# A change to a kernel

A Trainium2 kernel in Tile. Each change is traced through the code before it is run; then its result is given, and at the end why.

## The inputs

The reference program's inputs, by name, type and shape:

~~~text
L0_attn_a_batch: float32 [2, 2048, 256]
L0_attn_a_W_qkv: float32 [256, 768]
L0_attn_a_u_qkv: float32 [768]
L0_attn_a_sigma_qkv: float32 [1]
L0_attn_a_W_proj: float32 [256, 256]
L0_attn_a_u_proj: float32 [256]
L0_attn_a_sigma_proj: float32 [1]
L0_attn_b_W1: float32 [256, 256]
L0_attn_b_b1: float32 [256]
L0_attn_b_W2: float32 [16, 256]
L0_attn_b_b2: float32 [16]
L0_attn_b_W3: float32 [16, 256]
L0_attn_b_b3: float32 [16]
L0_attn_b_A: float32 [256, 16]
L0_ffn_gate_w: float32 [8, 256]
L0_ffn_gate_b: float32 [8]
L0_ffn_w1: float32 [8, 256, 256]
L0_ffn_b1: float32 [8, 256]
L0_ffn_w3: float32 [8, 256, 256]
L0_ffn_b3: float32 [8, 256]
L0_ffn_w2: float32 [8, 256, 256]
L0_ffn_b2: float32 [8, 256]
L0_ffn_ws1: float32 [512, 256]
L0_ffn_bs1: float32 [512]
L0_ffn_ws3: float32 [512, 256]
L0_ffn_bs3: float32 [512]
L0_ffn_ws2: float32 [256, 512]
L0_ffn_bs2: float32 [256]
~~~

## The kernel

This version passes the check below. Parts that the changes do not touch are left out, as marked.

~~~python
from contextlib import ExitStack
import concourse.bass as bass
import concourse.tile as tile
from concourse import mybir
from concourse._compat import with_exitstack
from concourse.masks import make_identity
F32 = mybir.dt.float32
BF16 = mybir.dt.bfloat16
I32 = mybir.dt.int32
AF = mybir.ActivationFunctionType
ALU = mybir.AluOpType
AX = mybir.AxisListType
PSUM = bass.MemoryType.PSUM
P = 128
D = 256
B = 2
N = 2048
H = 16
HD = 16
NG = 4
CH = 512
NB = CH // P
NCH = N // CH
TC = B * NCH
E = 8
TOPK = 2
SH = 512
NS = 16
NZ = D + 2 * NS
EPS = 1e-5
MASKED = -1e30
BLK = N // P
EB = (TOPK * N + E * (P - 1)) // P
WE = 3 * 2 * D
BE = 3 * D
XTS = 3
XNS = 4
FW = 8
WORDS = -(-EB // FW)
QTS = 6
KTS = NG * (NCH + 1)
LOW = -3e38
LAG = 3
# ... lines 44 to 67 left out
):
    nc = tc.nc
    const = ctx.enter_context(tc.tile_pool(name="const", bufs=1))
    small = ctx.enter_context(tc.tile_pool(name="small", bufs=3))
    X = []
    for c in range(TC):
        t = const.tile([P, NB, D], F32, tag=f"x{c}", name=f"x{c}")
        X.append(t)
    def load_x(c):
        return X[c], x[c * CH:(c + 1) * CH, :].rearrange("(n p) d -> p n d", p=P)
    for c in range(2):
        nc.sync.dma_start(*load_x(c))
    ident = const.tile([P, P], F32, tag="ident", name="ident")
    make_identity(nc, ident)
    nhalf = const.tile([P, NB], F32, tag="nhalf", name="nhalf")
    nc.gpsimd.memset(nhalf, -0.5)
    def stat_steps(xc, nm, halves=False):
        st = small.tile([P, NB, 6], F32, tag="lnst", name=f"lnst_{nm}")
        mv = small.tile([P, NB, 2], F32, tag="lnmv", name=f"lnmv_{nm}")
        ve = small.tile([P, NB], F32, tag="lnve", name=f"lnve_{nm}")
        rs = small.tile([P, NB], F32, tag="lnrs", name=f"lnrs_{nm}")
        for i in range(NB):
            nc.vector.bn_stats(st[:, i, :], xc[:, i, :])
            nc.vector.bn_aggr(mv[:, i, :], st[:, i, :])
            if i == 1 and halves:
                yield 1
        nc.vector.tensor_scalar_add(ve, mv[:, :, 1], EPS)
# ... lines 95 to 97 left out
    def norm_steps(xc, xn, nm, stats=None, eng=None):
        mv, rs = stats or (yield from stat_steps(xc, nm))
        for i in range(NB):
            (eng or nc.vector).tensor_scalar(
                xn[:, i, :], xc[:, i, :], mv[:, i, 0:1], rs[:, i:i + 1], ALU.subtract, ALU.mult
            )
        yield 1
    def flip_steps(xn, xT, bank, nm):
        for d in range(2):
            ps = bank(f"flip_{nm}_{d}")
            for i in range(NB):
                nc.tensor.transpose(
                    ps[:, i * P:(i + 1) * P], xn[:, i, d * P:(d + 1) * P], ident
                )
            nc.scalar.copy(xT[:, d, :], ps)
            yield 1
    XS = [tc.dram_tile([EB * P, D], F32, name=f"xs{b}") for b in range(B)]
    YS = [tc.dram_tile([EB * P, D], F32, name=f"ys{b}") for b in range(B)]
    with tc.tile_pool(name="aw", bufs=1) as aw, ExitStack() as aw_ctx:
        maskq = aw.tile([P, CH], F32, tag="maskq", name="maskq")
# ... lines 118 to 122 left out
        junk = aw.tile([P, CH], BF16, tag="junk", name="junk")
        zeros = aw.tile([P, D], F32, tag="zeros", name="zeros")
        nc.gpsimd.memset(zeros, 0.0)
        later = [load_x(c) for c in range(2, TC)]
        later += [
            (t.rearrange("(p r) d -> p r d", p=P)[:, r, :], zeros) for t in XS for r in range(EB)
        ]
        heads = ident.rearrange("p (j r) -> p j r", r=32)
        kbias = aw.tile([P, 1], F32, tag="kbias", name="kbias")
        nc.vector.reduce_sum(kbias, heads[:, :, HD], axis=AX.X)
        qsel = aw.tile([P, 1], F32, tag="qsel", name="qsel")
        nc.vector.reduce_sum(qsel, heads[:, :, 0:HD], axis=AX.XY)
        nc.vector.tensor_scalar(qsel, qsel, HD ** -0.5, None, ALU.mult)
        nmax = []
        for i in range(2):
            t = aw.tile([P, NB, 32], F32, tag=f"nmax{i}", name=f"nmax{i}")
            nc.gpsimd.memset(t, 0.0)
            nmax.append(t)
        KT = []
        for i in range(KTS):
            t = aw.tile([P, CH], F32, tag=f"kT{i}", name=f"kT{i}")
            KT.append(t)
        V = []
        for c in range(NCH):
            t = aw.tile([P, NB, H, 32], F32, tag=f"v{c}", name=f"v{c}")
            V.append(t)
        ptp = aw_ctx.enter_context(tc.tile_pool(name="ptp", bufs=6))
        def wide(nm):
            return ptp.tile([P, 2, CH], F32, tag="pt", name=nm).rearrange("p a n -> p (a n)")
        def load_w(w_d, u_d, s_d, cols, nm):
            w = aw.tile([P, 2, cols], F32, tag=f"w_{nm}", name=f"w_{nm}")
            nc.scalar.dma_start(w, w_d.rearrange("(c p) n -> p c n", p=P))
            if cols > D:
                u = wide(f"u_{nm}")[:, 0:cols]
            else:
                u = aw.tile([P, cols], F32, tag="u", name=f"u_{nm}")
            nc.scalar.dma_start(u, u_d.partition_broadcast(P))
            sp = aw.tile([P, 1], F32, tag=f"sp_{nm}", name=f"sp_{nm}")
            nc.scalar.dma_start(sp, s_d.rearrange("a b -> (a b)").partition_broadcast(P))
            return w, u, sp
        loaded = load_w(wqkv, uqkv, sqkv, 3 * D, "qkv")
        w_qkv = loaded[0]
        ones = aw.tile([P, P], F32, tag="ones", name="ones")
        nc.gpsimd.memset(ones, 1.0)
        def spectral(w, u, sp, cols, nm, bank):
            n = cols // P
            v = aw.tile([P, 2], F32, tag=f"v_{nm}", name=f"v_{nm}")
            for c in range(2):
                nc.vector.tensor_tensor_reduce(
                    wide(f"t_{nm}_{c}")[:, 0:cols], w[:, c, :], u, 1.0, 0.0, ALU.mult, ALU.add, v[:, c:c + 1]
                )
            ps = bank(f"psr_{nm}")
# ... lines 175 to 180 left out
            r = aw.tile([P, n], F32, tag=f"r_{nm}", name=f"r_{nm}")
            nc.vector.tensor_copy(r, ps[:, 0:n])
            s = aw.tile([P, 2], F32, tag=f"s_{nm}", name=f"s_{nm}")
# ... lines 184 to 189 left out
            f = aw.tile([P, 1], F32, tag=f"f_{nm}", name=f"f_{nm}")
            ru = aw.tile([P, 1], F32, tag=f"ru_{nm}", name=f"ru_{nm}")
# ... lines 192 to 198 left out
        with ExitStack() as ac:
            xnp = ac.enter_context(tc.tile_pool(name="xnp", bufs=1))
            xtp = ac.enter_context(tc.tile_pool(name="xtp", bufs=3))
            skp = ac.enter_context(tc.tile_pool(name="skp", bufs=2))
            qtp = ac.enter_context(tc.tile_pool(name="qtp", bufs=QTS))
            oap = ac.enter_context(tc.tile_pool(name="oap", bufs=2))
            otp = ac.enter_context(tc.tile_pool(name="otp", bufs=2))
            okp = ac.enter_context(tc.tile_pool(name="okp", bufs=1))
            ps_st = ac.enter_context(tc.tile_pool(name="ps_st", bufs=2, space=PSUM))
            ps_m = ac.enter_context(tc.tile_pool(name="ps_m", bufs=4, space=PSUM))
# ... lines 209 to 211 left out
            LAST = (1, 0)
            def bank(nm):
                return ps_m.tile([P, CH], F32, tag="mm", name=nm)
            def prepare(b, c, g):
                if g == 0:
                    xn = xnp.tile([P, NB, D], F32, tag="xn", name=f"xna_{b}_{c}")
                    yield from norm_steps(
                        X[b * NCH + c], xn, f"a{b}_{c}", stats.pop((b, c)), nc.gpsimd
                    )
                    t = xnT[b, c] = xtp.tile([P, 2, CH], F32, tag="xnT", name=f"xnTa_{b}_{c}")
# ... lines 222 to 229 left out
                qT[b, g, c] = qtp.tile(
                    [P, CH], F32, tag=f"qT{g}" if held else "qT", name=f"qT_{b}_{g}_{c}",
                    bufs=1 if held else QTS,
                )
                nc.scalar.activation(qT[b, g, c], ps, AF.Identity, scale=factors["q"])
                sk = skp.tile([P, CH], F32, tag="sk", name=f"sk_{b}_{g}_{c}")
# ... lines 236 to 244 left out
            def make_v(b, c, i):
# ... lines 246 to 253 left out
                nc.vector.tensor_scalar(
                    V[c][:, i:i + 2].rearrange("p n h r -> p (n h) r")[:, :, 0:HD],
                    ps.rearrange("p (n d) -> p n d", d=HD), factors["k"], None, ALU.mult,
                )
            class Maxima:
                def __init__(self, b, c, g):
                    self.unit, self.q = (b, c, g), qT[b, g, c]
                    self.part = small.tile(
                        [P, NB, 4, NCH], F32, tag="part", name=f"part_{b}_{g}_{c}"
                    )
                    self.full = [(kc, i) for kc in range(c) for i in range(NB)] + [(c, NB - 1)]
                    self.diag = [(c, i) for i in reversed(range(NB - 1))]
                    self.left = len(self.full) + len(self.diag)
                def pick(self, n):
                    self.left -= 1
                    for k, (_, i) in enumerate(self.diag):
                        if (i + 1) * P == n:
                            return self.diag.pop(k)
                    return self.full.pop(0) if self.full else self.diag.pop(0)
                def step(self, kc, i, j0):
                    b, c, g = self.unit
                    last = kc == c
                    n = (i + 1) * P if last else CH
                    pair = []
                    for j in range(j0, j0 + 2):
# ... lines 279 to 285 left out
                    for j, ps in pair:
                        m = self.part[:, i, j, kc:kc + 1]
                        if last:
                            nc.vector.tensor_tensor_reduce(
                                junk[:, :n], ps[:, :n], maskq[:, CH - n:], 1.0, LOW,
                                ALU.add, ALU.max, m,
                            )
                        else:
                            nc.vector.reduce_max(m, ps[:, :n], axis=AX.X)
            def shift(b, c, g, part, t):
                nc.vector.tensor_reduce(
                    t[:, :, 0:4], part[:, :, :, 0:c + 1], AX.X, ALU.max, negate=True
                )
                tt = small.tile([P, NB * 32], F32, tag="nmt", name=f"nmt_{b}_{g}_{c}", bufs=2)
                nc.vector.transpose(tt, t.rearrange("p n r -> p (n r)"))
                rows = qT[b, g, c][HD::32, :].rearrange("j (n a t) -> j n a t", a=4, t=32)
                for a in range(4):
                    nc.sync.dma_start(
                        rows[:, :, a, :],
                        tt[32 * a:32 * a + 4, :].rearrange("j (n t) -> j n t", t=32),
                    )
            acc = {}
            def softmaxes(b, c, g):
                q = qT[b, g, c]
                for n, kb in enumerate([*range(NB * c, NB * (c + 1)), *range(NB * c)]):
                    diag = kb >= NB * c
                    off = (kb - NB * c) * P if diag else 0
                    ks = slice((kb % NB) * P, (kb % NB + 1) * P)
                    k = kT[b, g, kb // NB]
                    pts = []
                    for h in range(2):
                        st = ps_st.tile([P, 2, CH], F32, tag="st", name=f"st_{b}_{g}_{c}_{kb}_{h}")
# ... lines 318 to 322 left out
                        pt = ptp.tile([P, 2, CH], F32, tag="pt", name=f"pt_{b}_{g}_{c}_{kb}_{h}")
# ... lines 324 to 332 left out
            def values(b, c, g, n, kb, off, pts):
# ... lines 334 to 339 left out
                if n == 0:
                    acc[b, c, g] = oap.tile([P, CH], F32, tag="oa", name=f"oa_{b}_{g}_{c}")
                    nc.scalar.copy(acc[b, c, g], o)
                else:
                    t = oap.tile([P, CH], F32, tag="op", name=f"op_{b}_{g}_{c}_{kb}", bufs=2)
                    nc.scalar.copy(t[:, off:], o[:, off:])
                    a = acc[b, c, g]
                    nc.gpsimd.tensor_tensor(a[:, off:], a[:, off:], t[:, off:], ALU.add)
            def finish(b, c, g):
                ot = acc.pop((b, c, g))
                ps = bank(f"pso_{b}_{g}_{c}")
                for i in range(NB):
                    nc.tensor.transpose(ps[:, i * P:(i + 1) * P], ot[:, i * P:(i + 1) * P], ident)
                pv = ps.rearrange("p (m r) -> p m r", r=32)
                rc = small.tile([P, NB * 4], F32, tag="rc", name=f"rc_{b}_{g}_{c}")
                nc.vector.reciprocal(rc, pv[:, :, HD])
                if g == 0:
                    otok[b, c] = okp.tile([P, NB, NG, 4 * HD], F32, tag="otok", name=f"otok_{b}_{c}")
                nc.vector.tensor_tensor(
                    otok[b, c][:, :, g, :].rearrange("p n (j d) -> p n j d", d=HD),
                    pv[:, :, 0:HD].rearrange("p (n j) d -> p n j d", j=4),
                    rc.rearrange("p (n j) -> p n j", j=4).unsqueeze(3).to_broadcast([P, NB, 4, HD]),
                    ALU.mult,
                )
            def project(b, c, i, box):
                if i not in box:
# ... lines 366 to 373 left out
                    box[i] = otp.tile([P, CH], F32, tag="oT", name=f"oT_{b}_{c}_{i}")
# ... lines 375 to 377 left out
                for k in range(2):
                    for d in range(2):
# ... lines 380 to 383 left out
                        )
                xs = X[b * NCH + c][:, i:i + 2, :].rearrange("p n d -> p (n d)")
                nc.vector.scalar_tensor_tensor(xs, pj, factors["p"], xs, ALU.mult, ALU.add)
            units = [(b, c, g) for b in range(B) for c in order[b] for g in range(NG)]
            def preparations(n):
                todo = [units[n + 1]] if n + 1 < len(units) else []
                todo = [u for u in todo if u[:2] != LAST]
                if units[n][:2] == (0, NCH - 1):
                    todo.append((*LAST, units[n][2]))
                return (
                    (s for u in todo for s in prepare(*u)),
                    sum(4 if u[2] == 0 else 1 for u in todo),
                )
            ahead = {}
            for n in range(len(units)):
                for u in ([units[n + 1]] if n + 1 < len(units) else []) + [
                    (*LAST, units[n][2])
                ] * (units[n][:2] == (0, NCH - 1)):
                    if u[2] == 0 and (u[:2] != LAST or n < NG * NCH):
                        ahead[n - 2] = u[:2]
            def statistics(b, c):
                stats[b, c] = yield from stat_steps(X[b * NCH + c], f"a{b}_{c}", True)
            def make_vs(b, c):
                todo = [(b, c, 0), (b, c, 2)] if (b, c) != LAST else []
                if b == LAST[0] and c == order[b][0]:
                    todo += [(*LAST, 0), (*LAST, 2)]
                for k, v in enumerate(todo):
                    after(k + 1, make_v, *v)
            tick = [0]
            due = []
            def after(k, fn, *args):
                due.append((tick[0] + k, fn, args))
            def proceed():
                tick[0] += 1
                now = [d for d in due if d[0] <= tick[0]]
                due[:] = [d for d in due if d[0] > tick[0]]
                for _, fn, args in now:
                    fn(*args)
            def count(c):
                return NB * (c + 1)
# ... lines 424 to 429 left out
            for _ in range(3):
                next(first)
            f = factors["k"] = spectral(*loaded, 3 * D, "qkv", bank)
            factors["q"] = aw.tile([P, 1], F32, tag="fq", name="fq")
# ... lines 434 to 440 left out
            coming, steps, stat = iter(()), 0, iter(())
            while na < len(units) or due or behind:
                cols, n_m = CH, CH
                run_a = na < len(units) and ready.get(na, tick[0] + 1) <= tick[0]
                run_m = nm < len(units) and nm - na < QTS - 1
                if run_a:
                    u = units[na]
                    if sm is None:
                        sm = softmaxes(*u)
                        left_a = count(u[1])
                        if u[2] == 0 and u[0] == 1:
                            make_vs(u[0], u[1])
                    done = count(u[1]) - left_a
                    cols = CH - done * P if done < NB else CH
                if run_m:
                    w = units[nm]
                    if mx is None:
                        for _ in coming:
                            pass
# ... lines 460 to 463 left out
                        if nm in ahead:
                            stat = statistics(*ahead[nm])
                        if w[2] == 0 and w[0] == 0:
                            after(mx.left - 1, make_v, w[0], w[1], 0)
                            after(mx.left, make_v, w[0], w[1], 2)
                    kc, i = mx.pick(cols)
                    n_m = (i + 1) * P if kc == w[1] else CH
                for h in range(2):
                    if run_a:
                        got = next(sm)
                    if run_m:
                        mx.step(kc, i, 2 - 2 * h)
                if behind:
                    values(*behind)
                    behind = None
                if run_a:
                    behind = (*u, *got)
                    left_a -= 1
                    if not left_a:
                        sm, na = None, na + 1
                        after(4, finish, *u)
# ... lines 485 to 488 left out
                if run_m:
                    small_set = n_m <= 256 or not run_a
                    if steps and (small_set or steps == 4 or mx.left <= steps + 1):
                        next(coming, None)
                        steps -= 1
                    elif small_set:
                        next(stat, None)
                    if nm == 1 and not mx.left:
                        factors["p"] = spectral(*loaded, D, "proj", bank)
                    if later:
                        nc.sync.dma_start(*later.pop(0))
                    if not mx.left:
                        shift(*w, mx.part, nmax[nm % 2])
                        ready[nm] = tick[0] + LAG
                        mx, nm = None, nm + 1
                proceed()
    fw = ctx.enter_context(tc.tile_pool(name="fw", bufs=1))
    cw = ctx.enter_context(tc.tile_pool(name="cw", bufs=1))
    ew = ctx.enter_context(tc.tile_pool(name="ew", bufs=3))
    rw = ctx.enter_context(tc.tile_pool(name="rw", bufs=2))
    ps_ab = ctx.enter_context(tc.tile_pool(name="ps_ab", bufs=4, space=PSUM))
    ps_y = ctx.enter_context(tc.tile_pool(name="ps_y", bufs=2, space=PSUM))
    ps_x = ctx.enter_context(tc.tile_pool(name="ps_x", bufs=2, space=PSUM))
    ctx.enter_context(tc.manual_schedule())
    def weight(src, shape, nm, eng):
        t = fw.tile(shape, F32, tag=nm, name=nm)
        eng.dma_start(t, src)
        return t
    def row(src, n, nm, eng):
        t = fw.tile([P, n], F32, tag=nm, name=nm)
        eng.dma_start(t, src.partition_broadcast(P))
        return t
# ... lines 521 to 526 left out
    bs2_s = row(bs2, D, "bs2", nc.sync)
    ws2_s = weight(ws2, [P, 4, D], "ws2", nc.sync)
    we_s = fw.tile([P, E * WE], F32, tag="we", name="we")
    for e in range(E):
# ... lines 531 to 534 left out
    before = fw.tile([P, E, E], F32, tag="before", name="before")
# ... lines 536 to 540 left out
    tri = fw.tile([P, P], BF16, tag="tri", name="tri")
# ... lines 542 to 546 left out
    one = fw.tile([P, P], BF16, tag="one", name="one")
    nc.gpsimd.memset(one, 1.0)
    level = fw.tile([P, TOPK, E], F32, tag="level", name="level")
# ... lines 550 to 552 left out
    zero = fw.tile([P, E * BLK], BF16, tag="zero", name="zero")
    nc.gpsimd.memset(zero, 0.0)
    fill = fw.tile([P, E, BLK], F32, tag="fill", name="fill")
    for k in range(BLK):
        nc.gpsimd.memset(fill[:, :, k:k + 1], float(P * k))
    slot_j = fw.tile([1, WORDS * FW, E], F32, tag="slot_j", name="slot_j")
    for j in range(WORDS * FW):
        nc.gpsimd.memset(slot_j[:, j, :], float(j))
    place = fw.tile([1, WORDS, FW], F32, tag="place", name="place")
    for j in range(FW):
        nc.gpsimd.memset(place[:, :, j:j + 1], float(8 ** j))
    between = fw.tile([1, 1], F32, tag="between", name="between")
    def side_bank(nm):
        return ps_x.tile([P, CH], F32, tag="px", name=nm)
    scores, picks, sel, slots, gates, words = {}, {}, {}, {}, {}, {}
    xhat, xhatT = {}, {}
    live, held = [0], [0]
    added, mixed, sorted_, placed, joined, ran = set(), set(), set(), set(), set(), set()
    def feature_major(nm):
        while live[0] >= XTS:
            yield None
        live[0] += 1
        return cw.tile([P, 2, CH], F32, tag="xT", name=f"xT_{nm}", bufs=XTS)
    def token_major(nm):
        while held[0] >= XNS:
            yield None
        held[0] += 1
        return cw.tile([P, NB, D], F32, tag="xn", name=f"xn_{nm}", bufs=XNS)
    def normed(xc, xn, nm):
        st = small.tile([P, NB, 6], F32, tag="lnst", name=f"lnst_{nm}")
        mv = small.tile([P, NB, 2], F32, tag="lnmv", name=f"lnmv_{nm}")
        ve = small.tile([P, NB], F32, tag="lnve", name=f"lnve_{nm}")
        rs = small.tile([P, NB], F32, tag="lnrs", name=f"lnrs_{nm}")
# ... lines 586 to 593 left out
        for i in range(NB):
            nc.vector.tensor_scalar(
                xn[:, i, :], xc[:, i, :], mv[:, i, 0:1], rs[:, i:i + 1], ALU.subtract, ALU.mult
            )
            if i % 2:
                yield (0.8, 0, 0, 0)
    def flipped(xn, xT, nm):
        for d in range(2):
            ps = side_bank(f"flip_{nm}_{d}")
            for i in range(NB):
                nc.tensor.transpose(
                    ps[:, i * P:(i + 1) * P], xn[:, i, d * P:(d + 1) * P], ident
                )
            nc.scalar.copy(xT[:, d, :], ps)
            yield (0, 0.6, 0.45, 0)
    def route(f, c):
        b, q = divmod(c, NCH)
        nm = f"{f}_{c}"
        while f == 1 and c not in mixed:
            yield None
        if q == 0:
            scores[f, b] = rw.tile([P, BLK, E], F32, tag="lg", name=f"lg_{f}_{b}", bufs=1)
            picks[f, b] = rw.tile([P, TOPK, BLK, E], F32, tag="pick", name=f"pick_{f}_{b}", bufs=1)
            sel[f, b] = rw.tile([P, E, BLK], BF16, tag="sel", name=f"sel_{f}_{b}", bufs=1)
# ... lines 618 to 621 left out
        nc.gpsimd.tensor_tensor(
            X[c], X[c], bs2_s.unsqueeze(1).to_broadcast([P, NB, D]), ALU.add
        )
        xT = yield from feature_major(f"f{nm}")
        yield from flipped(xn, xT, f"f{nm}")
        xhatT[f, c] = xT
        ps = side_bank(f"psl_{nm}")
# ... lines 629 to 635 left out
        nc.vector.tensor_tensor(
            lg, ps[:, :NB * E].rearrange("p (n e) -> p n e", e=E),
            gb_s.unsqueeze(1).to_broadcast([P, NB, E]), ALU.add,
        )
        yield (0.2, 0, 1.2, 0)
        ge = small.tile([P, NB, E, E], F32, tag="ge", name=f"ge_{nm}", bufs=2)
# ... lines 642 to 645 left out
        nc.vector.tensor_tensor(
            ge, ge, before.unsqueeze(1).to_broadcast([P, NB, E, E]), ALU.mult
        )
        yield (0.8, 0, 0, 0)
        up = small.tile([P, NB, E], F32, tag="rup", name=f"rup_{nm}", bufs=2)
        dn = small.tile([P, NB, E], F32, tag="rdn", name=f"rdn_{nm}", bufs=2)
# ... lines 652 to 661 left out
        nc.vector.tensor_tensor(
            sel[f, b][:, :, blk].rearrange("p e n -> p n e"), pk[:, 0, blk, :], pk[:, 1, blk, :],
            ALU.add,
        )
        yield (0.6, 0, 0, 0)
    def sort(f, b):
        nm = f"{f}_{b}"
        s = sel[f, b].rearrange("p e n -> p (e n)")
        run = rw.tile([P, E * BLK], BF16, tag="run", name=f"run_{nm}", bufs=1)
        nc.vector.tensor_tensor_scan(run, s, zero, 0.0, ALU.add, ALU.add)
        nc.vector.tensor_tensor(run, run, s, ALU.subtract)
        yield (0.8, 0, 0, 0)
        ps = side_bank(f"psr_{nm}")
# ... lines 675 to 681 left out
        u = rw.tile([P, E + 1], F32, tag="u", name=f"u_{nm}", bufs=1)
# ... lines 683 to 685 left out
        cnt = rw.tile([P, E], F32, tag="cnt", name=f"cnt_{nm}", bufs=1)
        nc.vector.tensor_tensor(cnt, u[:, 1:], u[:, 0:E], ALU.subtract)
        over = rw.tile([P, E, BLK], F32, tag="over", name=f"over_{nm}", bufs=1)
# ... lines 689 to 691 left out
        nbl = rw.tile([P, E], F32, tag="nbl", name=f"nbl_{nm}", bufs=1)
        nc.vector.reduce_sum(nbl, over, axis=AX.X)
        ex = rw.tile([P, E, E], F32, tag="ex", name=f"ex_{nm}", bufs=1)
        nc.vector.tensor_tensor(ex, before, nbl.unsqueeze(1).to_broadcast([P, E, E]), ALU.mult)
        yield (0.8, 0, 0, 0)
        base = rw.tile([P, E], F32, tag="base", name=f"base_{nm}", bufs=1)
        nc.vector.reduce_sum(base, ex, axis=AX.X)
        sh = rw.tile([P, E], F32, tag="sh", name=f"sh_{nm}", bufs=1)
        nc.vector.scalar_tensor_tensor(sh, base, float(P), u[:, 0:E], ALU.mult, ALU.subtract)
        pos = rw.tile([P, E, BLK], F32, tag="pos", name=f"pos_{nm}", bufs=1)
        nc.vector.tensor_tensor(
            pos, ps[:, 0:n].rearrange("p (e n) -> p e n", e=E),
            sh.unsqueeze(2).to_broadcast([P, E, BLK]), ALU.add,
        )
        yield (0.7, 0, 0, 0)
        at = rw.tile([P, TOPK, BLK], F32, tag="at", name=f"at_{nm}", bufs=1)
        pr = rw.tile([P, BLK, E], F32, tag="pr", name=f"pr_{nm}", bufs=1)
        slots[f, b] = rw.tile([P, TOPK, BLK], I32, tag="slot", name=f"slot_{nm}")
        for k in range(TOPK):
            nc.vector.tensor_tensor(
                pr, picks[f, b][:, k], pos.rearrange("p e n -> p n e"), ALU.mult
            )
            nc.vector.reduce_sum(at[:, k, :], pr, axis=AX.X)
        nc.vector.tensor_copy(slots[f, b], at)
        sorted_.add((f, b))
        yield (1.2, 0, 0, 0)
        nc.vector.tensor_tensor(base, base, nbl, ALU.add)
        past = rw.tile([1, WORDS * FW, E], F32, tag="past", name=f"past_{nm}", bufs=1)
        nc.vector.tensor_tensor(
            past, slot_j, base[0:1].unsqueeze(1).to_broadcast([1, WORDS * FW, E]), ALU.is_ge
        )
        who = rw.tile([1, WORDS, FW], F32, tag="who", name=f"who_{nm}", bufs=1)
        nc.vector.reduce_sum(who.rearrange("p w j -> p (w j)"), past, axis=AX.X)
        yield (1.0, 0, 0, 0)
        nc.vector.scalar_tensor_tensor(who, who, float(E - 1), place, ALU.min, ALU.mult)
        wf = rw.tile([1, WORDS], F32, tag="wf", name=f"wf_{nm}", bufs=1)
        nc.vector.reduce_sum(wf, who, axis=AX.X)
        words[f, b] = rw.tile([1, WORDS], I32, tag="words", name=f"words_{nm}")
        nc.vector.tensor_copy(words[f, b], wf)
        yield (0.5, 0, 0, 0)
    def weigh(f, b):
        nm = f"{f}_{b}"
        lg = scores[f, b]
        m = rw.tile([P, BLK], F32, tag="m", name=f"m_{nm}", bufs=1)
# ... lines 736 to 741 left out
        g = gates[f, b] = rw.tile([P, TOPK, BLK], F32, tag="gate", name=f"gate_{nm}")
        pr = rw.tile([P, BLK, E], F32, tag="prg", name=f"prg_{nm}", bufs=1)
        for k in range(TOPK):
            nc.vector.tensor_tensor(pr, picks[f, b][:, k], lg, ALU.mult)
            nc.vector.reduce_sum(g[:, k, :], pr, axis=AX.X)
        nc.vector.tensor_tensor(g, g, m.unsqueeze(1).to_broadcast([P, TOPK, BLK]), ALU.mult)
        yield (1.5, 0, 0, 0)
    def scatter(f, b):
        while (f, b) not in sorted_:
            yield None
        for c in range(NCH):
            for i in range(NB):
                for k in range(TOPK):
                    n = c * NB + i
                    ins = nc.gpsimd.indirect_dma_start(
                        out=XS[b], out_offset=bass.IndirectOffsetOnAxis(
                            ap=slots[f, b][:, k, n:n + 1], axis=0
                        ),
                        in_=xhat[f, b * NCH + c][:, i, :], in_offset=None,
                    )
                    tc.declare_no_dep(ins.ins, group=f"sc{f}_{b}", reason="the slots differ")
                    tc.add_to_no_dep_group(f"sc{f}_{b}", ins.ins)
                    nc.gpsimd.memset(between, 0.0)
                    yield (0, 0, 0, 1.35)
            held[0] -= 1
        for _ in range(2):
            yield (0, 0, 0, 1.0)
        placed.add((f, b))
    def combine(f, c):
        b, q = divmod(c, NCH)
        while (f, b) not in ran:
            yield None
        got = {}
        for i in range(NB + 2):
            if i < NB:
                n = q * NB + i
                for k in range(TOPK):
                    y = ew.tile([P, D], F32, tag="yg", name=f"yg_{f}_{c}_{i}_{k}", bufs=5)
                    nc.gpsimd.indirect_dma_start(
                        out=y, out_offset=None, in_=YS[b],
                        in_offset=bass.IndirectOffsetOnAxis(
                            ap=slots[f, b][:, k, n:n + 1], axis=0
                        ),
                    )
                    got[i, k] = y
                    yield (0, 0, 0, 1.3)
            elif q == NCH - 1:
                yield (0, 0, 0, 1.5)
            if i > 1:
                n = q * NB + i - 2
                for k in range(TOPK):
                    nc.vector.scalar_tensor_tensor(
                        X[c][:, i - 2, :], got.pop((i - 2, k)), gates[f, b][:, k, n:n + 1],
                        X[c][:, i - 2, :], ALU.mult, ALU.add,
                    )
                yield (0.85, 0, 0, 0)
        if f == 0:
            joined.add(c)
            return
        while (f, c) not in added:
            yield None
        nc.sync.dma_start(
            out[c * CH:(c + 1) * CH, :].rearrange("(n p) d -> p n d", p=P), X[c]
        )
    def mixer(c):
        while c not in joined or (0, c) not in added:
            yield None
        xc = X[c]
# ... lines 810 to 813 left out
        z = cw.tile([P, NB, NZ], F32, tag="z", name=f"z_{c}")
        for i in range(NB):
# ... lines 816 to 822 left out
            yield (0.5, 0, 1.0, 0)
        live[0] -= 1
        zz = z[:, :, 0:D]
        t = cw.tile([P, NB, D], F32, tag="spt", name=f"spt_{c}")
        u = cw.tile([P, NB, D], F32, tag="spu", name=f"spu_{c}")
# ... lines 828 to 833 left out
        bcm = small.tile([P, NB, NS], F32, tag="bcm", name=f"bcm_{c}", bufs=2)
        bc = small.tile([P, NB], F32, tag="bc", name=f"bc_{c}", bufs=2)
# ... lines 836 to 842 left out
        yield (0, 0, 0, 2.5)
        nc.vector.scalar_tensor_tensor(u, zz, 0.0, u, ALU.max, ALU.add)
        yield (1.2, 0, 0, 0)
        nc.gpsimd.tensor_tensor(xn, xn, u, ALU.mult)
        yield (0, 0, 0, 2.5)
        for i in range(NB):
            nc.vector.scalar_tensor_tensor(
                xc[:, i, :], xn[:, i, :], bc[:, i:i + 1], xc[:, i, :], ALU.mult, ALU.add
            )
            if i % 2:
                if i == NB - 1:
                    mixed.add(c)
                    held[0] -= 1
                yield (0.85, 0, 0, 0)
    def shared(f, c):
        nm = f"{f}_{c}"
        xT = xhatT.pop((f, c))
        h = []
        for i in range(4):
            cs = slice(i * P, (i + 1) * P)
            t = cw.tile([P, CH], F32, tag="hsh", name=f"hsh_{nm}_{i}", bufs=4)
            for w, side in ((ws1_s, 0), (ws3_s, 1)):
                ps = ps_ab.tile([P, CH], F32, tag="ab", name=f"s{side}_{nm}_{i}")
                for d in range(2):
                    nc.tensor.matmul(ps, w[:, d, cs], xT[:, d, :], start=d == 0, stop=d == 1)
                if not side:
                    nc.scalar.activation(t, ps, AF.Silu, bias=bs1_s[:, i:i + 1])
                    yield (0, 0.7, 1.72, 0)
                else:
                    nc.vector.scalar_tensor_tensor(
                        t, ps, bs3_s[:, i:i + 1], t, ALU.add, ALU.mult
                    )
                    if i == 3:
                        live[0] -= 1
                    yield (0.75, 0, 1.72, 0)
            h.append(t)
        ps = [
            ps_y.tile([P, 2, D], F32, tag="py", name=f"sy_{nm}_{i}") for i in range(NB // 2)
        ]
        for k in range(2):
            for d in range(4):
                for i in (k, k + 2):
                    nc.tensor.matmul(
                        ps[i // 2][:, k, :], h[d][:, i * P:(i + 1) * P], ws2_s[:, d, :],
                        start=d == 0, stop=d == 3,
                    )
                if k == 0 or d < 3:
                    yield (0, 0, 0.86, 0)
        for i in range(NB // 2):
            xs = X[c][:, 2 * i:2 * i + 2, :]
            nc.vector.tensor_add(xs, xs, ps[i])
        added.add((f, c))
        yield (1.4, 0, 0.86, 0)
    def routed(f, b):
        xs, turned, h, reg = {}, {}, {}, {}
        nm = f"{f}_{b}"
        ws = {
            e: [
                nc.values_load(
                    words[f, b][0:1, w:w + 1], engines=[e], min_val=0, max_val=8 ** FW - 1,
                    skip_runtime_bounds_check_because="words of eight experts",
                )
                for w in range(WORDS)
            ]
            for e in (mybir.EngineType.PE, mybir.EngineType.DVE)
        }
        def expert(j, eng):
            return (ws[eng][j // FW] >> (3 * (j % FW))) & (E - 1)
        def load(j):
            if j < EB:
                xs[j] = ew.tile([P, D], F32, tag="xs", name=f"xs_{nm}_{j}", bufs=4)
                nc.sync.dma_start(xs[j], XS[b][j * P:(j + 1) * P, :])
        def turn(i):
            halves = [t for t in ((h.pop(i, None), 0), (xs.pop(i + 3, None), 1)) if t[0] is not None]
            if not halves:
                return
            ps = ps_ab.tile([P, 2, D], F32, tag="ab", name=f"tr_{nm}_{i}")
            for t, k in halves:
                for d in range(2):
                    nc.tensor.transpose(
                        ps[:, k, d * P:(d + 1) * P], t[:, d * P:(d + 1) * P], ident
                    )
            turned[i] = ew.tile([P, 2, D], F32, tag="turned", name=f"turned_{nm}_{i}", bufs=3)
            a, z = halves[0][1], halves[-1][1] + 1
            nc.scalar.copy(turned[i][:, a:z, :], ps[:, a:z, :])
        def up(j):
            if j >= EB:
                return
            v = expert(j, mybir.EngineType.PE) * WE
            o = expert(j, mybir.EngineType.DVE) * BE
            ps = ps_ab.tile([P, CH], F32, tag="ab", name=f"eu_{nm}_{j}")
            t = turned[j - 3]
            for d in range(2):
                nc.tensor.matmul(
                    ps, t[:, 1, d * P:(d + 1) * P], we_s[:, bass.ds(v + d * CH, CH)],
                    start=d == 0, stop=d == 1,
                )
            a = ew.tile([P, CH], F32, tag="ea", name=f"ea_{nm}_{j}", bufs=2)
            nc.vector.tensor_add(a, ps, be_s[:, bass.ds(o, CH)])
            t = ew.tile([P, D], F32, tag="es", name=f"es_{nm}_{j}", bufs=2)
            nc.scalar.activation(t, a[:, 0:D], AF.Silu)
            h[j] = (t, a)
        def gate(j):
            if j < EB:
                t, a = h[j]
                nc.vector.tensor_tensor(t, t, a[:, D:], ALU.mult)
                h[j] = t
        def down(j):
            if j < 0:
                return
            v = expert(j, mybir.EngineType.PE) * WE
            o = expert(j, mybir.EngineType.DVE) * BE
            ps = ps_y.tile([P, CH], F32, tag="py", name=f"ed_{nm}_{j}")
            t = turned[j]
            for d in range(2):
                nc.tensor.matmul(
                    ps[:, 0:D], t[:, 0, d * P:(d + 1) * P],
                    we_s[:, bass.ds(v + 2 * CH + d * D, D)],
                    start=d == 0, stop=d == 1,
                )
            y = ew.tile([P, D], F32, tag="ey", name=f"ey_{nm}_{j}", bufs=2)
            nc.vector.tensor_add(y, ps[:, 0:D], be_s[:, bass.ds(o + CH, D)])
            nc.sync.dma_start(YS[b][j * P:(j + 1) * P, :], y)
        for j in range(4):
            load(j)
        yield (0, 0, 2.5, 0)
        for j in range(3):
            turn(j - 3)
            if j == 0:
                up(0)
                yield (0.7, 0.8, 1.9, 0)
        gate(0)
        yield (0.4, 0.9, 0.5, 0)
        for i in range(EB + 1):
            up(i + 1)
            yield (0.7, 0.45, 1.72, 0)
            down(i - 1)
            if i < EB:
                turn(i)
            load(i + 4)
            yield (0.4, 0.6, 1.3, 0)
            gate(i + 1)
            yield (0.42, 0, 0, 0)
        ran.add((f, b))
    rows = [(f, b) for f in range(2) for b in range(B)]
    def chunks(b):
        return range(b * NCH, (b + 1) * NCH)
    def routing():
        for f, b in rows:
            for c in chunks(b):
                yield from route(f, c)
            yield from sort(f, b)
            yield from weigh(f, b)
    def moving():
        yield from scatter(0, 0)
        yield from scatter(0, 1)
        for f, b in rows[:2]:
            for c in chunks(b):
                yield from combine(f, c)
            yield from scatter(1, b)
        for c in range(TC):
            yield from combine(1, c)
    def mixing():
        for c in range(TC):
            yield from mixer(c)
    LEAD = 1.6
    free = [0.0] * 4
    sides = [[0.0, routing(), None], [0.0, moving(), None], [0.0, mixing(), None]]
    def beside(idle):
        moved = True
        any_ = False
        while moved:
            moved = False
            for s in sorted(sides, key=lambda s: s[0]):
                now = free[2]
                if s[0] > now and not idle:
                    continue
                if not idle and any(free[e] > now + LEAD - 0.8 for e in (0, 1, 3)):
                    continue
                step = next(s[1], 0)
                if step == 0:
                    sides.remove(s)
                    moved = any_ = True
                    break
                if step is None:
                    continue
                start = max(now, s[0])
                end = start
                for e, t in enumerate(step):
                    if t:
                        free[e] = max(free[e], start if e != 2 else now) + t
                        end = max(end, free[e])
                s[0] = end + 0.3
                moved = any_ = True
                if idle:
                    free[2] = max(free[2], min(s[0] for s in sides))
                break
        return any_
    todo = list(rows)
    shares = [(f, c) for f in range(2) for c in range(TC)]
    current = shared_now = None
    while sides or todo or shares or current or shared_now:
        idle = not (shared_now or current)
        if shared_now is None:
            fit = [s for s in shares if s in xhatT]
            late = [s for s in shares if s[0] == 1]
            if fit and (
                live[0] >= XTS or not (current or (todo and todo[0] in placed))
            ):
                shares.remove(fit[0])
                shared_now = shared(*fit[0])
        if shared_now is None and current is None and todo and todo[0] in placed:
            current = routed(*todo.pop(0))
        main = shared_now or current
        if main is None:
            assert beside(True) or not sides
            continue
        step = next(main, None)
        if step is None:
            if main is shared_now:
                shared_now = None
            else:
                current = None
            continue
        free[2] += step[2]
        for e in (0, 1, 3):
            if step[e]:
                free[e] = max(free[e], free[2]) + step[e]
        beside(False)
def _laid_out(i):
    import numpy as np
    a = {k.removeprefix("L0_"): np.asarray(v) for k, v in i.items()}
    def rows(w):
        return w.reshape(w.shape[0] // P, P, w.shape[1]).transpose(1, 0, 2)
    def per_expert(w):
        wt = w.transpose(0, 2, 1)
        return wt.reshape(E, wt.shape[1] // P, P, wt.shape[2]).transpose(2, 0, 1, 3)
    w1, w3, w2 = (per_expert(a[f"ffn_{k}"]) for k in ("w1", "w3", "w2"))
    def joined(w):
        q, k, v = (w[..., i * D:(i + 1) * D] for i in range(3))
        qk = np.stack([t.reshape(*t.shape[:-1], H, HD) for t in (q, k)], axis=-2)
        return np.concatenate([qk.reshape(*w.shape[:-1], 2 * D), v], axis=-1)
# ... lines 1085 to 1107 left out
def kernel(**inputs):
# ... lines 1109 to 1113 left out
    for name, a in _laid_out(inputs).items():
        a = np.ascontiguousarray(a)
        arrays[f"in_{name}_dram"] = a
        args.append(
            nc.dram_tensor(
# ... lines 1119 to 1121 left out
    args.append(nc.dram_tensor("out_0_dram", (B * N, D), F32, kind="ExternalOutput").ap())
# ... lines 1123 to 1127 left out
~~~

## The check

Each version is built for the chip and then run in the instruction-level simulator with its race detector on. The run must end, and the outputs must be finite and agree with the reference within bounds. A version can fail by a data race, a semaphore race, a deadlock, NaN or inf, wrong values, a read of memory that it has not written, or a refusal by the build. The simulator fills memory that was never written with NaN and refuses most reads of bytes that still belong to an earlier tile. Tile gives a tile its slot at its first write; tiles of one tag take their slots in the order in which the code first writes them, while other ready work may be reordered; a deadlock over slots is found when the kernel is built.

## Change 1, to the kernel above

~~~diff
--- before.py
+++ after.py
@@ -772,11 +772,11 @@
         while (f, b) not in ran:
             yield None
         got = {}
-        for i in range(NB + 2):
+        for i in range(NB + 1):
             if i < NB:
                 n = q * NB + i
                 for k in range(TOPK):
-                    y = ew.tile([P, D], F32, tag="yg", name=f"yg_{f}_{c}_{i}_{k}", bufs=5)
+                    y = ew.tile([P, D], F32, tag="yg", name=f"yg_{f}_{c}_{i}_{k}", bufs=4)
                     nc.gpsimd.indirect_dma_start(
                         out=y, out_offset=None, in_=YS[b],
                         in_offset=bass.IndirectOffsetOnAxis(
@@ -785,14 +785,14 @@
                     )
                     got[i, k] = y
                     yield (0, 0, 0, 1.3)
-            elif q == NCH - 1:
-                yield (0, 0, 0, 1.5)
-            if i > 1:
-                n = q * NB + i - 2
+            else:
+                yield (0, 0, 0, 2.0)
+            if i > 0:
+                n = q * NB + i - 1
                 for k in range(TOPK):
                     nc.vector.scalar_tensor_tensor(
-                        X[c][:, i - 2, :], got.pop((i - 2, k)), gates[f, b][:, k, n:n + 1],
-                        X[c][:, i - 2, :], ALU.mult, ALU.add,
+                        X[c][:, i - 1, :], got.pop((i - 1, k)), gates[f, b][:, k, n:n + 1],
+                        X[c][:, i - 1, :], ALU.mult, ALU.add,
                     )
                 yield (0.85, 0, 0, 0)
         if f == 0:
@@ -876,23 +876,21 @@
                         live[0] -= 1
                     yield (0.75, 0, 1.72, 0)
             h.append(t)
-        ps = [
-            ps_y.tile([P, 2, D], F32, tag="py", name=f"sy_{nm}_{i}") for i in range(NB // 2)
-        ]
-        for k in range(2):
-            for d in range(4):
-                for i in (k, k + 2):
+        for n in range(NB // 2):
+            ps = ps_y.tile([P, 2, D], F32, tag="py", name=f"sy_{nm}_{n}")
+            for k in range(2):
+                i = 2 * n + k
+                for d in range(4):
                     nc.tensor.matmul(
-                        ps[i // 2][:, k, :], h[d][:, i * P:(i + 1) * P], ws2_s[:, d, :],
+                        ps[:, k, :], h[d][:, i * P:(i + 1) * P], ws2_s[:, d, :],
                         start=d == 0, stop=d == 3,
                     )
-                if k == 0 or d < 3:
-                    yield (0, 0, 0.86, 0)
-        for i in range(NB // 2):
-            xs = X[c][:, 2 * i:2 * i + 2, :]
-            nc.vector.tensor_add(xs, xs, ps[i])
-        added.add((f, c))
-        yield (1.4, 0, 0.86, 0)
+                if k == 1:
+                    xs = X[c][:, 2 * n:2 * n + 2, :]
+                    nc.vector.tensor_add(xs, xs, ps)
+                    if n == 1:
+                        added.add((f, c))
+                yield (0.7 * k, 0, 1.72, 0)
     def routed(f, b):
         xs, turned, h, reg = {}, {}, {}, {}
         nm = f"{f}_{b}"
@@ -909,11 +907,11 @@
         def expert(j, eng):
             return (ws[eng][j // FW] >> (3 * (j % FW))) & (E - 1)
         def load(j):
-            if j < EB:
+            if j < EB and j not in xs:
                 xs[j] = ew.tile([P, D], F32, tag="xs", name=f"xs_{nm}_{j}", bufs=4)
                 nc.sync.dma_start(xs[j], XS[b][j * P:(j + 1) * P, :])
         def turn(i):
-            halves = [t for t in ((h.pop(i, None), 0), (xs.pop(i + 3, None), 1)) if t[0] is not None]
+            halves = [t for t in ((h.pop(i, None), 0), (xs.pop(i + 4, None), 1)) if t[0] is not None]
             if not halves:
                 return
             ps = ps_ab.tile([P, 2, D], F32, tag="ab", name=f"tr_{nm}_{i}")
@@ -931,7 +929,7 @@
             v = expert(j, mybir.EngineType.PE) * WE
             o = expert(j, mybir.EngineType.DVE) * BE
             ps = ps_ab.tile([P, CH], F32, tag="ab", name=f"eu_{nm}_{j}")
-            t = turned[j - 3]
+            t = turned[j - 4]
             for d in range(2):
                 nc.tensor.matmul(
                     ps, t[:, 1, d * P:(d + 1) * P], we_s[:, bass.ds(v + d * CH, CH)],
@@ -939,7 +937,7 @@
                 )
             a = ew.tile([P, CH], F32, tag="ea", name=f"ea_{nm}_{j}", bufs=2)
             nc.vector.tensor_add(a, ps, be_s[:, bass.ds(o, CH)])
-            t = ew.tile([P, D], F32, tag="es", name=f"es_{nm}_{j}", bufs=2)
+            t = ew.tile([P, D], F32, tag="es", name=f"es_{nm}_{j}", bufs=3)
             nc.scalar.activation(t, a[:, 0:D], AF.Silu)
             h[j] = (t, a)
         def gate(j):
@@ -966,20 +964,22 @@
         for j in range(4):
             load(j)
         yield (0, 0, 2.5, 0)
-        for j in range(3):
-            turn(j - 3)
-            if j == 0:
+        for j in range(4):
+            turn(j - 4)
+            load(j + 4)
+            if j == 1:
+                yield (0, 0.8, 0.5, 0)
                 up(0)
-                yield (0.7, 0.8, 1.9, 0)
+                yield (0.7, 0.45, 1.72, 0)
+        yield (0.4, 0.9, 0.5, 0)
         gate(0)
-        yield (0.4, 0.9, 0.5, 0)
-        for i in range(EB + 1):
+        for i in range(EB + 2):
             up(i + 1)
             yield (0.7, 0.45, 1.72, 0)
-            down(i - 1)
-            if i < EB:
-                turn(i)
-            load(i + 4)
+            down(i - 2)
+            if i > 0:
+                turn(i - 1)
+            load(i + 7)
             yield (0.4, 0.6, 1.3, 0)
             gate(i + 1)
             yield (0.42, 0, 0, 0)
@@ -1040,29 +1040,25 @@
         return any_
     todo = list(rows)
     shares = [(f, c) for f in range(2) for c in range(TC)]
-    current = shared_now = None
-    while sides or todo or shares or current or shared_now:
-        idle = not (shared_now or current)
-        if shared_now is None:
+    mains = {}
+    turn_of = 0
+    while sides or todo or shares or mains:
+        if "share" not in mains:
             fit = [s for s in shares if s in xhatT]
-            late = [s for s in shares if s[0] == 1]
-            if fit and (
-                live[0] >= XTS or not (current or (todo and todo[0] in placed))
-            ):
+            wait = "experts" in mains or (todo and todo[0] in placed)
+            if fit and (live[0] >= XTS or not wait):
                 shares.remove(fit[0])
-                shared_now = shared(*fit[0])
-        if shared_now is None and current is None and todo and todo[0] in placed:
-            current = routed(*todo.pop(0))
-        main = shared_now or current
-        if main is None:
+                mains["share"] = shared(*fit[0])
+        if "experts" not in mains and todo and todo[0] in placed:
+            mains["experts"] = routed(*todo.pop(0))
+        if not mains:
             assert beside(True) or not sides
             continue
-        step = next(main, None)
+        name = sorted(mains)[turn_of % len(mains)]
+        turn_of += 1
+        step = next(mains[name], None)
         if step is None:
-            if main is shared_now:
-                shared_now = None
-            else:
-                current = None
+            del mains[name]
             continue
         free[2] += step[2]
         for e in (0, 1, 3):
~~~

### Trace

1. Hunks in order.
 - `combine`: loop `NB + 2` becomes `NB + 1`, tag `yg` goes from 5 to 4 bufs, and the add lags by one block instead of two.
 - `shared`: the two `py` tiles open together become one per `n`, with two column groups in one bank. `added` moves to `n == 1`.
 - `load`: gains the guard `j not in xs`.
 - `turn` and `up`: offset 3 becomes 4 (dicts `xs`, `turned`).
 - `es`: 2 bufs become 3.
 - `routed` prologue and main loop: four turns first, `down(i - 2)`, `turn(i - 1)`, `load(i + 7)`, `EB + 2` trips.
 - Driver: dict `mains` alternates `shared` and `routed` steps.

2. `combine` indices. i=0 gathers (0,0) and (0,1). i=1 gathers (1,*) and adds block 0 into `X[c][:, 0, :]`. i=3 gathers (3,*) and adds block 2. i=4 gathers nothing and adds block 3. Gate column `n = q * NB + i - 1` matches the gather's `n` of one trip earlier. All eight tiles are popped, and the second `n` is set after the gathers have used the first.

3. Do four `yg` slots suffice? At i=2 the gather (2,0) needs the slot of (0,0), whose reader was issued at i=1. Most live at once: (i-1)×2 + i×2 = 4. `moving` runs one `combine` at a time, so no second user of the tag exists. Each awaited release lies earlier in the trace.

4. `shared` output. `ps` is [P, 2, 256] F32, 2048 bytes, one bank. For n=0, k=0, i=0: four matmuls with start at d=0 and stop at d=3. Then k=1, i=1, same bank, columns 256..511. The Trainium skill's PSUM page says a first matmul clears the has_written bits of the whole bank, not the data. Group k=0 has closed at d=3 before k=1 starts, so its sum remains. n=1 covers i=2 and 3. The add covers `X[c][:, 2 * n:2 * n + 2, :]`, both shapes [P,2,256], one PSUM input. All four blocks are added once.

5. Can `added` be seen too early? It is set at `if n == 1` under `k == 1`, after the last `tensor_add` is traced and before the yield. `mixer` and the final store in `combine` both test it, so their instructions follow the add on `X[c]` and Tile's dependency tracking sees them.

6. Can `py` deadlock now that experts' steps fall between k=0 and k=1? The open `sy` tile holds one slot. The experts' `down` takes the other, and its matmuls, its `tensor_add` and so its release are all in the same step. With two mains, `turn_of` alternates, so one experts' step sits between. A freshly created `routed` starts with loads, not `down`. Thus at most one `ed` tile comes between, and even strict rotation returns to the `sy` slot only after its add. The `ab` tiles are written and read within one step by every user, so none is left open.

7. Expert prologue by hand, tag `turned` with 3 slots. Loads 0..3 fill the four `xs` slots.
 - j=0: `turn(-4)` pops xs[0], writes turned[-4] half 1 (slot 0); load(4).
 - j=1: `turn(-3)` pops xs[1] (slot 1); load(5); `up(0)` reads turned[-4].
 - j=2: turned[-2] (slot 2); load(6).
 - j=3: turned[-1] reuses slot 0; load(7).
 
 Four tiles in three slots looked wrong, but `up(0)` is traced at j=1, before turned[-1], so slot 0 is released by then. Each load follows the pop of its slot's old tile.

8. First trips.
 - i=0: `up(1)` reads turned[-3]; `down(-2)` returns; no turn; load(7) is refused since 7 is still in `xs`; `gate(1)`.
 - i=1: `up(2)` reads turned[-2]; `turn(0)` takes h[0] and xs[4] into slot 1, last read by `up(1)`; load(8) takes the slot of 4.
 - i=2: `up(3)` reads turned[-1]; `down(0)` reads turned[0] half 0; `turn(1)` goes to slot 2, free after `up(2)`.
 - i=3: `up(4)` reads turned[0] half 1, which is xs[4].

9. Middle trip i=20: `up(21)` reads turned[17] half 1, filled from xs[21]. `down(18)` reads turned[18] half 0, written at i=19 from h[18]. `turn(19)` replaces turned[16], last read by `up(20)` at i=19 and `down(16)` at i=18. load(27) follows the pop of xs[23], leaving 24..27: four tiles.

10. Is h[j] a tile when turned? `gate(19)` ran at i=18 and `h[j] = t` dropped the tuple; `turn(19)` is at i=20. `gate(0)` precedes the loop. For `es`, `up(i + 1)` writes while i-1 and i are live: three tiles, three bufs. i-2 was turned one trip before. `ea` ends at the same trip's `gate`, so two bufs hold. `ey` is unchanged.

11. Last trips. EB = (4096 + 1016) // 128 = 39, trips 0..40. load(38) is at i=31. `turn(34)` at i=35 pops xs[38], and `up(38)` at i=37 reads it. `turn(35)` has only h[35], so halves 0:1 are copied and only half 0 is read. `turn(38)` is at i=39, `down(38)` at i=40. `turn(39)` at i=40 finds neither and returns. Rows 0..38 of `YS` are all stored before `ran.add`.

12. Space: `es` adds 256×4 = 1 KiB, `yg` drops 1 KiB; net 0 bytes. PSUM stays 4+2+2 = 8 banks.

13. Driver: can nothing be runnable? With `mains` empty, `fit` is empty and `todo[0]` is not placed, so every placed row has run. `live` then counts only tiles of a route or mixer in progress, below 3. While experts run with `live` at 3, a share starts or already runs and releases its tile after i=3. xn: `scatter(1, 0)` precedes the combines of chunks 4..7, so mixer 4 cannot take a tile before it. Neither main yields None, so `del mains[name]` happens only at the end.

14. Does overlap break shared state? One `routed` and one `shared` exist at a time, so `hsh`, `turned`, `xs` have one owner. Both touch different tiles, and `X[c]` only shares, sides and combines update, through tracked accesses. `scatter(1, b)` follows the combines of b and hence `ran`, so XS[b] and YS[b] are not overwritten ahead of their traced readers. `words` is set two steps after `sorted_`, against 32 scatter steps before `placed`. The unseen part of `sort` does not stand between these.

15. Weighing: no fault was followed to a failure. The riskiest new access is turned[-1] reusing turned[-4]'s slot, closed by `up(0)` under `if j == 1`. Next is the half-filled `sy` bank beside `ed`, closed by the same-step add in `down`. The elided parts of `mixer` and `route` limit certainty slightly. The forecast is a pass.

Verdict before the run: it passes the check (chance of passing: 91 in 100).

### Result

The version passed the check.

## Why change 1 passed

A near version deadlocked:

~~~text
DeadlockException: Deadlock detected!
Tile ed_0_0_0_12724 (needed by I-12725, InstMatmult from kernel.py::958) is waiting for a slot of tag 'py' of pool 'ps_y' (bufs=2); all of that tag's slots are held by sy_0_4_0_12708, sy_0_4_1_12709.
If the tiles on a line above must be live at the same time, raise bufs= for their tag or give some of them another tag.
  line 1121, in kernel: with tile.TileContext(nc) as tc:
~~~

From that version to this one:

~~~diff
--- before.py
+++ after.py
@@ -877,21 +877,19 @@
                     yield (0.75, 0, 1.72, 0)
             h.append(t)
-        ps = [
-            ps_y.tile([P, 2, D], F32, tag="py", name=f"sy_{nm}_{i}") for i in range(NB // 2)
-        ]
-        for k in range(2):
-            for d in range(4):
-                for i in (k, k + 2):
+        for n in range(NB // 2):
+            ps = ps_y.tile([P, 2, D], F32, tag="py", name=f"sy_{nm}_{n}")
+            for k in range(2):
+                i = 2 * n + k
+                for d in range(4):
                     nc.tensor.matmul(
-                        ps[i // 2][:, k, :], h[d][:, i * P:(i + 1) * P], ws2_s[:, d, :],
+                        ps[:, k, :], h[d][:, i * P:(i + 1) * P], ws2_s[:, d, :],
                         start=d == 0, stop=d == 3,
                     )
-                if k == 0 or d < 3:
-                    yield (0, 0, 0.86, 0)
-        for i in range(NB // 2):
-            xs = X[c][:, 2 * i:2 * i + 2, :]
-            nc.vector.tensor_add(xs, xs, ps[i])
-        added.add((f, c))
-        yield (1.4, 0, 0.86, 0)
+                if k == 1:
+                    xs = X[c][:, 2 * n:2 * n + 2, :]
+                    nc.vector.tensor_add(xs, xs, ps)
+                    if n == 1:
+                        added.add((f, c))
+                yield (0.7 * k, 0, 1.72, 0)
     def routed(f, b):
         xs, turned, h, reg = {}, {}, {}, {}
~~~

The easiest place to break is tag `py`, whose two slots serve both `shared` and `down`. The new `name = sorted(mains)[turn_of % len(mains)]` puts expert steps between the steps of a share.

The near version made both tiles through `for i in range(NB // 2)`, took both slots in its first step by the matmuls under `for i in (k, k + 2)`, and yielded seven times before either `tensor_add`. A `down` step in that window asked for a third slot. The message shows it: `ed_0_0_0_12724`, needed by I-12725, waits while `sy_0_4_0_12708` and `sy_0_4_1_12709` hold all of the tag. The adds that would free them are issued later by the driver than that matmul. The remaining `sy` matmuls likely sit behind it under `manual_schedule`.

Here `ps_y.tile(...)` stands inside `for n in range(NB // 2)`, and `nc.vector.tensor_add(xs, xs, ps)` runs under `k == 1` before that step yields. Only one `sy` tile is therefore open across a yield. The other slot serves `ed`, whose add stands in the same `down` call.

The rule of two slots and the waiter come from the message; the order comes from the code.

The shared bank also holds. Group k=0 finishes at d=3 before k=1 starts, and the PSUM page of the Trainium skill says that a first matmul clears bits, not data.

The trace in hindsight. Step 6 decided it: one open `sy` tile, and an `ed` tile that is filled and added within one step. Step 4 covers the two groups in one bank.

Step 3 is false as written: "(i-1)×2 + i×2 = 4". The live tiles are at most two for block i-1 and two for block i, 2 + 2 = 4, whatever i is; the printed sum gives 6 at i=2. Its conclusion of four slots stands.

The pass settles for the simulator the open doubts about the left-out parts of `mixer`, `route` and `sort`. The chip is not run.

To carry over. When two generators that share a tile tag begin to alternate, count the tiles that each keeps open across a yield, and check that the sum plus the next request fits `bufs`, with each freeing read traced before the request that needs it.
